# A change to a kernel

A Trainium2 kernel in Tile for eight cores. Each change is traced through the code before it is run; then its result is given, and at the end why.

## The reference

~~~python
import numpy as np
import jax
import jax.numpy as jnp
def _softmax(x, axis=-1):
    return jax.nn.softmax(x, axis=axis)
def _gelu(x):
    return jax.nn.gelu(x, approximate=True)
def _silu(x):
    return jax.nn.silu(x)
def _sigmoid(x):
    return jax.nn.sigmoid(x)
def _layernorm(x, axis=-1, eps=1e-05):
    m = jnp.mean(x, axis=axis, keepdims=True)
    v = jnp.var(x, axis=axis, keepdims=True)
    return (x - m) / jnp.sqrt(v + eps)
def _scatter_add(tgt, idx, src, axis=0):
    return tgt.at[idx].add(src)
def _segment_sum(src, seg, n):
    return jax.ops.segment_sum(src, seg, n)
kernel_name = 'mk_seq_preln_d1_jaxref_r8_dafdef'
def setup_float32(seed: int=0):
    np.random.seed(seed)
    _w = jnp.asarray
    def _L0_attn_setup():
        import jax, jax.numpy as jnp
        import numpy as np
        import math
        H = 16
        EPS = 1e-05
        key = jax.random.key(0)
        ks = jax.random.split(key, 4)
        B, T, D = (2, 256, 128)
        s = 1.0 / math.sqrt(D)
        return {'x': jax.random.normal(ks[0], (B, T, D), dtype=jnp.float32), 'ln_g': jnp.ones((D,), jnp.float32), 'ln_b': jnp.zeros((D,), jnp.float32), 'Wq': jax.random.normal(ks[1], (D, D), jnp.float32) * s, 'bq': jnp.zeros((D,), jnp.float32), 'Wk': jax.random.normal(ks[2], (D, D), jnp.float32) * s, 'bk': jnp.zeros((D,), jnp.float32), 'Wv': jax.random.normal(ks[3], (D, D), jnp.float32) * s, 'bv': jnp.zeros((D,), jnp.float32)}
    _L0_attn_in = _L0_attn_setup()
    def _L0_ffn_setup():
        import jax, jax.numpy as jnp
        import numpy as np
        B, T, C = (2, 128, 128)
        H = 512
        E_R, E_S, K = (8, 2, 2)
        def _rmsnorm(x, g):
            eps = jnp.finfo(x.dtype).eps
            return x * jax.lax.rsqrt(jnp.mean(x * x, axis=-1, keepdims=True) + eps) * g
        def _experts_mlp(x, g, W1, b1, W2, b2):
            xn = _rmsnorm(x, g)
            h = jnp.einsum('btc,ech->bteh', xn, W1) + b1
            h = jax.nn.gelu(h, approximate=False)
            return jnp.einsum('bteh,ehc->btec', h, W2) + b2
        key = jax.random.key(0)
        ks = jax.random.split(key, 12)
        s = 0.02
        return {'u': jax.random.normal(ks[0], (B, T, C), dtype=jnp.float32), 'g_shared': jnp.ones((C,), jnp.float32), 'W1_s': jax.random.normal(ks[1], (E_S, C, H), jnp.float32) * s, 'b1_s': jax.random.normal(ks[2], (E_S, H), jnp.float32) * s, 'W2_s': jax.random.normal(ks[3], (E_S, H, C), jnp.float32) * s, 'b2_s': jax.random.normal(ks[4], (E_S, C), jnp.float32) * s, 'g_routed': jnp.ones((C,), jnp.float32), 'W1_r': jax.random.normal(ks[5], (E_R, C, H), jnp.float32) * s, 'b1_r': jax.random.normal(ks[6], (E_R, H), jnp.float32) * s, 'W2_r': jax.random.normal(ks[7], (E_R, H, C), jnp.float32) * s, 'b2_r': jax.random.normal(ks[8], (E_R, C), jnp.float32) * s, 'centroids': jax.random.normal(ks[9], (C, E_R), jnp.float32) * s}
    _L0_ffn_in = _L0_ffn_setup()
    _d = {'L0_attn_x': _L0_attn_in['x'], 'L0_attn_ln_g': _L0_attn_in['ln_g'], 'L0_attn_ln_b': _L0_attn_in['ln_b'], 'L0_attn_Wq': _L0_attn_in['Wq'], 'L0_attn_bq': _L0_attn_in['bq'], 'L0_attn_Wk': _L0_attn_in['Wk'], 'L0_attn_bk': _L0_attn_in['bk'], 'L0_attn_Wv': _L0_attn_in['Wv'], 'L0_attn_bv': _L0_attn_in['bv'], 'L0_ffn_g_shared': _L0_ffn_in['g_shared'], 'L0_ffn_W1_s': _L0_ffn_in['W1_s'], 'L0_ffn_b1_s': _L0_ffn_in['b1_s'], 'L0_ffn_W2_s': _L0_ffn_in['W2_s'], 'L0_ffn_b2_s': _L0_ffn_in['b2_s'], 'L0_ffn_g_routed': _L0_ffn_in['g_routed'], 'L0_ffn_W1_r': _L0_ffn_in['W1_r'], 'L0_ffn_b1_r': _L0_ffn_in['b1_r'], 'L0_ffn_W2_r': _L0_ffn_in['W2_r'], 'L0_ffn_b2_r': _L0_ffn_in['b2_r'], 'L0_ffn_centroids': _L0_ffn_in['centroids']}
    _x0 = _d['L0_attn_x']
    _d['L0_attn_x'] = jax.random.normal(jax.random.fold_in(jax.random.key(0), 1), (4, 1024, 128), dtype=_x0.dtype)
    del _x0
    return _d
def reference_float32(L0_attn_x, L0_attn_ln_g, L0_attn_ln_b, L0_attn_Wq, L0_attn_bq, L0_attn_Wk, L0_attn_bk, L0_attn_Wv, L0_attn_bv, L0_ffn_g_shared, L0_ffn_W1_s, L0_ffn_b1_s, L0_ffn_W2_s, L0_ffn_b2_s, L0_ffn_g_routed, L0_ffn_W1_r, L0_ffn_b1_r, L0_ffn_W2_r, L0_ffn_b2_r, L0_ffn_centroids):
    def _L0_attn_ref(x, ln_g, ln_b, Wq, bq, Wk, bk, Wv, bv):
        import jax, jax.numpy as jnp
        import numpy as np
        import math
        H = 16
        EPS = 1e-05
        B, T, D = x.shape
        mu = jnp.mean(x, axis=-1, keepdims=True)
        var = jnp.mean(jnp.square(x - mu), axis=-1, keepdims=True)
        xn = (x - mu) * jax.lax.rsqrt(var + EPS) * ln_g + ln_b
        q = (xn @ Wq + bq).reshape(B, T, H, D // H)
        k = (xn @ Wk + bk).reshape(B, T, H, D // H)
        v = (xn @ Wv + bv).reshape(B, T, H, D // H)
        scale = 1.0 / math.sqrt(D // H)
        attn = jnp.einsum('bnhd,bmhd->bnmh', q, k) * scale
        w = jax.nn.softmax(attn, axis=2)
        y = jnp.einsum('bnmh,bmhd->bnhd', w, v).reshape(B, T, D)
        return y
    def _L0_ffn_ref(u, g_shared, W1_s, b1_s, W2_s, b2_s, g_routed, W1_r, b1_r, W2_r, b2_r, centroids):
        import jax, jax.numpy as jnp
        import numpy as np
        B, T, C = (2, 128, 128)
        H = 512
        E_R, E_S, K = (8, 2, 2)
        def _rmsnorm(x, g):
            eps = jnp.finfo(x.dtype).eps
            return x * jax.lax.rsqrt(jnp.mean(x * x, axis=-1, keepdims=True) + eps) * g
        def _experts_mlp(x, g, W1, b1, W2, b2):
            xn = _rmsnorm(x, g)
            h = jnp.einsum('btc,ech->bteh', xn, W1) + b1
            h = jax.nn.gelu(h, approximate=False)
            return jnp.einsum('bteh,ehc->btec', h, W2) + b2
        h_s = _experts_mlp(u, g_shared, W1_s, b1_s, W2_s, b2_s).sum(axis=-2)
        scores = jax.nn.sigmoid(u @ centroids)
        gpk, i_topk = jax.lax.top_k(scores, K)
        gk = gpk / scores.sum(axis=-1, keepdims=True)
        routed_all = _experts_mlp(u, g_routed, W1_r, b1_r, W2_r, b2_r)
        routed_topk = jnp.take_along_axis(routed_all, i_topk[..., None], axis=2)
        h_r = (gk[..., None] * routed_topk).sum(axis=-2)
        return u + h_s + h_r
    x = L0_attn_x
    x = x + _L0_attn_ref(_layernorm(x, axis=-1), L0_attn_ln_g, L0_attn_ln_b, L0_attn_Wq, L0_attn_bq, L0_attn_Wk, L0_attn_bk, L0_attn_Wv, L0_attn_bv)
    x = x + _L0_ffn_ref(_layernorm(x, axis=-1), L0_ffn_g_shared, L0_ffn_W1_s, L0_ffn_b1_s, L0_ffn_W2_s, L0_ffn_b2_s, L0_ffn_g_routed, L0_ffn_W1_r, L0_ffn_b1_r, L0_ffn_W2_r, L0_ffn_b2_r, L0_ffn_centroids)
    return x
_drawn_inputs = setup_float32
def setup_float32(seed=0):
    import zlib
    import numpy as np
    out = dict(_drawn_inputs(seed))
    spreads = {'L0_attn_ln_g': (1.0, 0.2),
     'L0_attn_ln_b': (0.0, 0.1),
     'L0_attn_bq': (0.0, 0.775),
     'L0_attn_bk': (0.0, 2.0),
     'L0_attn_bv': (0.0, 0.1),
     'L0_ffn_g_shared': (1.0, 0.6),
     'L0_ffn_g_routed': (1.0, 0.6)}
    factors = {'L0_ffn_b1_s': 22.048,
     'L0_ffn_b2_s': 4.134,
     'L0_ffn_W1_r': 8.0,
     'L0_ffn_b1_r': 8.0,
     'L0_ffn_W2_r': 8.0,
     'L0_ffn_b2_r': 26.892,
     'L0_ffn_centroids': 8.0}
    for name, (base, spread) in spreads.items():
        noise = np.random.default_rng([zlib.crc32(name.encode()), seed]).standard_normal(out[name].shape)
        drawn = base * np.exp(spread * noise) if base else spread * noise
        out[name] = jnp.asarray(drawn.astype(out[name].dtype))
    for name, factor in factors.items():
        out[name] = (out[name] * factor).astype(out[name].dtype)
    return out
def setup_inputs():
    return {k: jnp.asarray(v).astype(jnp.bfloat16) for k, v in setup_float32(0).items()}
def reference(**inputs):
    out = reference_float32(**{k: v.astype(jnp.float32) for k, v in inputs.items()})
    return jax.tree.map(lambda v: v.astype(jnp.bfloat16), out)
~~~

## The kernel

This version passes the check below.

~~~python
import concourse.bass as bass
from concourse import mybir
from concourse.masks import make_identity
F32 = mybir.dt.float32
FR = mybir.dt.float32r
BF16 = mybir.dt.bfloat16
I32 = mybir.dt.int32
U32 = mybir.dt.uint32
ALU = mybir.AluOpType
AF = mybir.ActivationFunctionType
AX = mybir.AxisListType
G = 4
WARM = 10
EG = 5
PRE = 4
FILL = (768, 512, 512)
SCALE = 1.0 / (8.0 ** 0.5)
L_LO, L_HI = 2.0 ** -60, 2.0 ** 100
EPS = 1e-5
RMS_EPS = 1.1920928955078125e-07
E_CONST = 2.718281828459045
def input_shard_spec():
    return {"L0_attn_x": (("core_a", "core_b"), None, None)}
def flat(ap):
    return ap.rearrange("p a b -> p (a b)")
def kernel(tc, ins, outs):
    nc = tc.nc
    with (
        tc.sbuf_pool(name="const", bufs=1) as cp,
        tc.sbuf_pool(name="work", bufs=1) as wp,
        tc.psum_pool(name="ps", bufs=1) as pp,
    ):
        with tc.manual_schedule():
            _body(tc, nc, ins, outs[0], cp, wp, pp)
def _body(tc, nc, ins, out, cp, wp, pp):
    x = ins["L0_attn_x"][0]
    pid = nc.partition_id()
    half = pid & 1
    DV, PO, AC, PE = nc.vector, nc.gpsimd, nc.scalar, nc.tensor
    x_sb = cp.tile([128, 8, 128], BF16, name="x_sb")
    xo_sb = cp.tile([128, 4, 128], BF16, name="xo_sb")
    wq_raw = cp.tile([128, 128], BF16, name="wq_raw")
    wk_raw = cp.tile([128, 128], BF16, name="wk_raw")
    wv = cp.tile([128, 128], BF16, name="wv")
    brow_raw = cp.tile([1, 2, 128], BF16, name="brow_raw")
    colb = cp.tile([128, 4], BF16, name="colb")
    g0b = cp.tile([128, 2], BF16, name="g0b")
    bv_bc = cp.tile([128, 128], BF16, name="bv_bc")
    w1 = cp.tile([128, 10, 512], BF16, name="w1")
    w1z = cp.tile([128, 10, 512], BF16, name="w1z")
    w1p = cp.tile([128, 10, 512], BF16, name="w1p")
    w2 = cp.tile([128, 10, 4, 128], BF16, name="w2")
    b2 = cp.tile([10, 128], BF16, name="b2")
    cent_b = cp.tile([128, 2, 8], BF16, name="cent_b")
    cent_d = cp.tile([128, 8], F32, name="cent_d")
    cent_hl = cp.tile([128, 2, 8], BF16, name="cent_hl")
    xr = x.rearrange("(t p) d -> p t d", p=128)
    nc.sync.dma_start(out=x_sb[:, 0:4, :], in_=xr[:, 0:4, :])
    nc.scalar.dma_start(out=x_sb[:, 4:8, :], in_=xr[:, 4:8, :])
    AC.preload_act_table_set("natural_log_exp_and_others")
    sy = nc.sync.dma_start
    sy(out=wk_raw[:], in_=ins["L0_attn_Wk"][:, :])
    sy(out=wq_raw[:], in_=ins["L0_attn_Wq"][:, :])
    sy(out=colb[:, 0:1], in_=ins["L0_attn_ln_g"][:, None])
    sy(out=colb[:, 1:2], in_=ins["L0_attn_ln_b"][:, None])
    sy(out=brow_raw[:, 0, :], in_=ins["L0_attn_bq"][None, :])
    sy(out=brow_raw[:, 1, :], in_=ins["L0_attn_bk"][None, :])
    sy(out=wv[:], in_=ins["L0_attn_Wv"][:, :])
    sy(out=bv_bc[:], in_=ins["L0_attn_bv"][None, :].broadcast_to([128, 128]))
    sy(out=colb[:, 2:3], in_=ins["L0_ffn_g_shared"][:, None])
    sy(out=colb[:, 3:4], in_=ins["L0_ffn_g_routed"][:, None])
    sy(out=g0b[:, 0:1], in_=ins["L0_ffn_g_shared"][None, 0:1].broadcast_to([128, 1]))
    sy(out=g0b[:, 1:2], in_=ins["L0_ffn_g_routed"][None, 0:1].broadcast_to([128, 1]))
    for nm, lo, hi in (("s", 0, 2), ("r", 2, 10)):
        a = ins["L0_ffn_W1_" + nm].rearrange("e c h -> c e h")
        sy(out=w1[1:128, lo:hi, :], in_=a[1:128, :, :])
        sy(out=w1[0:1, lo:hi, :], in_=ins["L0_ffn_b1_" + nm][None, :, :])
        sy(out=w1z[1:128, lo:hi, :], in_=a[0:1, :, :].broadcast_to([127, hi - lo, 512]))
    sy(
        out=xo_sb[:],
        in_=x[bass.ds(half * 512, 512), :].rearrange("(t p) d -> p t d", p=128),
    )
    sy(out=w2[:, 0:2, :, :], in_=ins["L0_ffn_W2_s"].rearrange("e (a p) c -> p e a c", p=128))
    sy(out=w2[:, 2:10, :, :], in_=ins["L0_ffn_W2_r"].rearrange("e (a p) c -> p e a c", p=128))
    sy(out=b2[0:8, :], in_=ins["L0_ffn_b2_r"][:, :])
    sy(out=b2[8:10, :], in_=ins["L0_ffn_b2_s"][:, :])
    sy(out=cent_b[:, 0, :], in_=ins["L0_ffn_centroids"][:, :])
    sy(out=cent_b[:, 1, :], in_=ins["L0_ffn_centroids"][0:1, :].broadcast_to([128, 8]))
    idb = cp.tile([128, 128], BF16, name="idb")
    idf = cp.tile([128, 128], F32, name="idf")
    idr = cp.tile([128, 128], FR, name="idr")
    wqp = cp.tile([128, 16, 32], FR, name="wqp")
    wkp = cp.tile([128, 16, 32], FR, name="wkp")
    wvr = cp.tile([128, 128], FR, name="wvr")
    brow = cp.tile([1, 2, 16, 32], BF16, name="brow")
    ones = cp.tile([1, 2], BF16, name="ones")
    col = cp.tile([128, 4], F32, name="col")
    g0f = cp.tile([128, 2], F32, name="g0f")
    qkb = cp.tile([128, 2, 4], F32, name="qkb")
    vaug = cp.tile([128, 8, 16, 32], BF16, name="vaug")
    lall = cp.tile([128, 2, 4, 2, 4], F32, name="lall")
    iota8 = cp.tile([128, 2, 8], F32, name="iota8")
    iota8i = cp.tile([128, 2, 8], I32, name="iota8i")
    expc = cp.tile([128, 16], F32, name="expc")
    mhalf = cp.tile([128, 2], F32, name="mhalf")
    ones2 = cp.tile([128, 2], F32, name="ones2")
    qp = cp.tile([128, G, 512], FR, name="qp")
    kp = cp.tile([128, G, 1024], FR, name="kp")
    xnT = cp.tile([128, 1024], FR, name="xnT")
    y_tok = cp.tile([128, 4, 128], F32, name="y_tok")
    flag = cp.tile([1, 1], I32, name="flag")
    warm = cp.tile([128, 512], BF16, name="warm")
    DV.memset(warm[:], 0.0)
    DV.memset(ones[:], 1.0)
    DV.memset(brow[:], 0.0)
    DV.memset(brow[:, 1, :, 8:9], 1.0)
    make_identity(nc, idb[:])
    PO.memset(wkp[:].bitcast(F32), 0.0)
    PO.memset(wqp[:].bitcast(F32), 0.0)
    make_identity(nc, idf[:])
    PO.memset(vaug[:, :, :, 9:32], 0.0)
    PO.memset(vaug[:, :, :, 8:9], 1.0)
    PO.memset(expc[:], E_CONST)
    PO.memset(w1z[0:1, :, :], 0.0)
    PO.memset(ones2[:], 1.0)
    PO.memset(mhalf[:], -0.5)
    PO.iota(iota8i[:], pattern=[[0, 2], [1, 8]], base=0, channel_multiplier=0)
    PO.tensor_copy(iota8[:], iota8i[:])
    z = wp.tile([128, 8, 128], FR, name="z")
    st1 = wp.tile([128, 8, 6], F32, name="st1")
    mv1 = wp.tile([128, 8, 2], F32, name="mv1")
    r1 = wp.tile([128, 8], F32, name="r1")
    nmr = wp.tile([128, 8], F32, name="nmr")
    def stats1(hh):
        sl = slice(4 * hh, 4 * hh + 4)
        for t in range(4 * hh, 4 * hh + 4):
            DV.bn_stats(st1[:, t, :], x_sb[:, t, :])
        for t in range(4 * hh, 4 * hh + 4):
            DV.bn_aggr(mv1[:, t, :], st1[:, t, :])
        DV.tensor_scalar(r1[:, sl], mv1[:, sl, 1], 1.0 + EPS, EPS * EPS, ALU.mult, ALU.add)
    def rstd1(hh):
        sl = slice(4 * hh, 4 * hh + 4)
        AC.activation(r1[:, sl], r1[:, sl], AF.Ln)
        AC.activation(r1[:, sl], r1[:, sl], AF.Exp, scale=-0.5)
    def z_act(t):
        AC.activation(z[:, t, :], x_sb[:, t, :], AF.Identity, scale=r1[:, t : t + 1], bias=nmr[:, t : t + 1])
    stats1(0)
    rstd1(0)
    for t in range(4, 8):
        DV.bn_stats(st1[:, t, :], x_sb[:, t, :])
    DV.scalar_tensor_tensor(nmr[:, 0:4], mv1[:, 0:4, 0], -1.0, r1[:, 0:4], ALU.mult, ALU.mult)
    z_act(0)
    for t in range(4, 8):
        DV.bn_aggr(mv1[:, t, :], st1[:, t, :])
    DV.tensor_scalar(r1[:, 4:8], mv1[:, 4:8, 1], 1.0 + EPS, EPS * EPS, ALU.mult, ALU.add)
    z_act(1)
    rstd1(1)
    z_act(2)
    z_act(3)
    DV.tensor_copy(idr[:], idb[:])
    DV.tensor_copy(col[:, 0:2], colb[:, 0:2])
    for t in (4, 5, 6, 7):
        DV.tensor_scalar(z[:, t, :], x_sb[:, t, :], mv1[:, t, 0:1], r1[:, t : t + 1], ALU.subtract, ALU.mult)
    for i in (1, 0):
        DV.tensor_copy(brow[:, i, :, 0:8], brow_raw[:, i, :].rearrange("p (h d) -> p h d", d=8))
    DV.tensor_copy(wkp[:, :, 0:8], wk_raw[:].rearrange("p (h d) -> p h d", d=8))
    DV.tensor_copy(wqp[:, :, 0:8], wq_raw[:].rearrange("p (h d) -> p h d", d=8))
    slot = [0]
    def stile():
        i = slot[0] = (slot[0] + 1) % 3
        return pp.tile([128, 2, 512], F32, name=f"s{i}", tag=f"s{i}", bufs=1, offset=4096 * i)
    def mtile(dt=F32):
        return pp.tile([128, 512 * 4 // mybir.dt.size(dt)], dt, name="m", tag="m", bufs=1, offset=12288)
    def ytile():
        return pp.tile([128, 512], F32, name="y", tag="y", bufs=1, offset=14336)
    def halves():
        i = slot[0] = (slot[0] + 1) % 3
        return [
            pp.tile([128, 512], F32, name=f"o{i}{c}", tag=f"o{i}{c}", bufs=1, offset=4096 * i + 2048 * c) for c in range(2)
        ]
    wps = stile()
    def idle(n, cols=512):
        for _ in range(n):
            PE.matmul(wps[:, 0, 0:cols], lhsT=warm[:, 0:128], rhs=warm[:, 0:cols], start=True, stop=True)
    idle(WARM)
    tx = halves()
    for t in range(8):
        PE.matmul(tx[t // 4][:, (t % 4) * 128 : (t % 4) * 128 + 128], lhsT=z[:, t, :], rhs=idr[:], start=True, stop=True)
        if 1 <= t < 6:
            idle(1, 256)
    bq = mtile()
    for i in range(2):
        for g in range(G):
            c = 2 * (4 * i + g)
            PE.matmul(bq[:, c : c + 2], lhsT=flat(brow[:, i, 4 * g : 4 * g + 4, :]), rhs=ones[:], start=True, stop=True)
    idle(2)
    AC.activation(xnT[:, 0:512], tx[0][:], AF.Identity, scale=col[:, 0:1], bias=col[:, 1:2])
    DV.tensor_scalar(xnT[:, 512:1024], tx[1][:], col[:, 0:1], col[:, 1:2], ALU.mult, ALU.add)
    DV.tensor_copy(
        qkb[:].rearrange("p i g -> p (i g)"), bq[:, 0:16].rearrange("p (k two) -> p k two", two=2)[:, :, 0]
    )
    def project(ps, g, i, lo, n, eng):
        wpad = (wqp, wkp)[i]
        dst = (qp, kp)[i][:, g, lo : lo + n]
        rhs = xnT[:, bass.ds(half * 512 + lo, n)] if i == 0 else xnT[:, lo : lo + n]
        PE.matmul(ps, lhsT=flat(wpad[:, 4 * g : 4 * g + 4, :]), rhs=rhs, start=True, stop=True)
        b = qkb[:, i, g : g + 1]
        if eng is AC:
            AC.activation(dst, ps, AF.Identity, bias=b)
        else:
            DV.tensor_scalar(dst, ps, b, None, ALU.add)
    def values(k):
        vp = (ytile, mtile)[k]()
        for u in range(4):
            t = 4 * k + u
            PE.matmul(vp[:, u * 128 : u * 128 + 128], lhsT=xnT[:, t * 128 : t * 128 + 128], rhs=wvr[:], start=True, stop=True)
        for u in range(0, 4, 2):
            t = 4 * k + u
            DV.tensor_tensor(
                vaug[:, t : t + 2, :, 0:8],
                vp[:, u * 128 : u * 128 + 256].rearrange("p (u h d) -> p u h d", u=2, d=8),
                bv_bc[:].rearrange("p (h d) -> p h d", d=8).unsqueeze(1).broadcast_to([128, 2, 16, 8]),
                ALU.add,
            )
    quads = [(hf, g, k) for hf in range(2) for g in range(G) for k in range(4)]
    NQ = len(quads)
    ptile = {}
    yt = {}
    def scores(q):
        hf, g, k = quads[q]
        s = [stile(), stile()]
        for u in range(2):
            kt = 2 * k + u
            for j in range(4):
                PE.matmul(
                    s[j // 2][:, j % 2, u * 256 : u * 256 + 256],
                    lhsT=kp[32 * j : 32 * j + 32, g, kt * 128 : kt * 128 + 128],
                    rhs=qp[32 * j : 32 * j + 32, g, hf * 256 : hf * 256 + 256],
                    start=True,
                    stop=True,
                    tile_position=(32 * j, 0),
                )
        p = wp.tile([128, 4, 512], BF16, name="p", tag="p", bufs=5)
        for c in range(2):
            AC.activation(p[:, 2 * c : 2 * c + 2, :], s[c][:], AF.Exp, scale=SCALE)
        ptile[q] = p
    def pad(q, fill, first):
        hf, g, k = quads[q]
        if (k == 0) == first:
            return
        for _ in range(fill // 128):
            PE.matmul(yt[hf, g][:, 0:128], lhsT=warm[:, 0:128], rhs=warm[:, 0:128], start=False, stop=False)
    def av(q):
        hf, g, k = quads[q]
        if k == 0:
            yt[hf, g] = ytile()
        for u in range(2):
            kt = 2 * k + u
            for j in range(4):
                PE.matmul(
                    yt[hf, g][32 * j : 32 * j + 32, 0:256],
                    lhsT=vaug[:, kt, 4 * g + j, :],
                    rhs=ptile[q][:, j, u * 256 : u * 256 + 256],
                    start=(kt == 0),
                    stop=(kt == 7),
                    tile_position=(0, 32 * j),
                )
        if k == 3:
            finish_a(hf, g)
    def finish_a(hf, g):
        yT = wp.tile([128, 256], F32, name="yT", tag="yT", bufs=2)
        DV.tensor_copy(yT[:], yt[hf, g][:, 0:256])
        yt[hf, g] = yT
    def finish_b(hf, g):
        yT = yt[hf, g]
        tp = mtile()
        for t in range(2):
            PE.transpose(tp[:, t * 128 : t * 128 + 128], yT[:, t * 128 : t * 128 + 128], idf[:])
        tv = tp[:, 0:256].rearrange("p (t j r) -> p t j r", t=2, r=32)
        lv = lall[:, hf, g, :, :]
        rc = wp.tile([128, 2, 4], F32, name="rc", tag="rc", bufs=2)
        DV.reciprocal(rc[:], tv[:, :, :, 8])
        dst = y_tok[:, 2 * hf : 2 * hf + 2, 32 * g : 32 * g + 32]
        DV.tensor_tensor(
            dst.rearrange("p t (j d) -> p t j d", d=8),
            tv[:, :, :, 0:8],
            rc[:].unsqueeze(3).broadcast_to([128, 2, 4, 8]),
            ALU.mult,
        )
        DV.tensor_copy(lv, tv[:, :, :, 8])
        if (hf, g) == (1, 3):
            verdict_a()
        DV.tensor_tensor(dst, dst, xo_sb[:, 2 * hf : 2 * hf + 2, 32 * g : 32 * g + 32], ALU.add)
    vd = {}
    def verdict_a():
        lf = lall[:].rearrange("p a b c d -> p (a b c d)")
        m = wp.tile([128, 64], F32, name="gm")
        mn = wp.tile([128, 1], F32, name="gmn")
        DV.tensor_single_scalar(m[:], lf, L_LO, ALU.is_ge)
        DV.scalar_tensor_tensor(m[:], lf, L_HI, m[:], ALU.is_le, ALU.mult)
        DV.tensor_reduce(mn[:], m[:], AX.X, ALU.min)
        vd[0] = mn
    def verdict_b():
        mn = vd[0]
        tot = mtile()
        PE.matmul(tot[0:1, 0:2], lhsT=mn[:], rhs=ones2[:], start=True, stop=True)
        vd[0] = tot
    def verdict_c():
        tot = vd[0]
        DV.tensor_single_scalar(flag[:], tot[0:1, 0:1], 127.5, ALU.is_ge)
    g0w = [False]
    def fold(e):
        k = 0 if e < 2 else 1
        if not g0w[0]:
            g0w[0] = True
            PO.tensor_copy(col[:, 2:4], colb[:, 2:4])
            PO.memset(col[0:1, 2:4], 1.0)
            PO.tensor_copy(g0f[:], g0b[:])
            PO.memset(un[:, :, 0:1], 1.0)
        PO.tensor_scalar(w1z[:, e, :], w1z[:, e, :], g0f[:, k : k + 1], None, ALU.mult)
    def fold_cent():
        PO.tensor_tensor(cent_d[:], cent_b[:, 0, :], cent_b[:, 1, :], ALU.subtract)
        PO.tensor_copy(cent_hl[:, 0, :], cent_d[:])
        PO.tensor_tensor(cent_hl[:, 1, :], cent_d[:], cent_hl[:, 0, :], ALU.subtract)
    def fold_b(e):
        k = 0 if e < 2 else 1
        DV.scalar_tensor_tensor(
            w1p[:, e, :], w1[:, e, :], col[:, 2 + k : 3 + k], w1z[:, e, :], ALU.mult, ALU.subtract
        )
    def shifted_attention():
        qf, kf = (a[:].rearrange("p g n -> p (g n)") for a in (qp, kp))
        vf = vaug[:].rearrange("p t h r -> p (t h r)")
        aug = cp.tile([128, 4, 32], F32, name="aug")
        ysum = cp.tile([128, 256], F32, name="ysum")
        kst = cp.tile([128, 1024], FR, name="kst")
        qst = cp.tile([128, 256], FR, name="qst")
        vst = cp.tile([128, 2, 128], BF16, name="vst")
        DV.memset(aug[:], 0.0)
        with tc.For_i(0, 4, 1) as g:
            with tc.For_i(0, 4, 1) as t:
                qs = bass.ds(g * 512 + t * 128, 128)
                DV.tensor_copy(kst[:], kf[:, bass.ds(g * 1024, 1024)])
                DV.tensor_copy(qst[:, 0:128], qf[:, qs])
                for j in range(4):
                    s = hpA[j % 2]
                    for c in range(2):
                        PE.matmul(
                            s[:, c, :],
                            lhsT=qst[32 * j : 32 * j + 32, 0:128],
                            rhs=kst[32 * j : 32 * j + 32, c * 512 : c * 512 + 512],
                            start=True, stop=True, tile_position=(32 * j, 0),
                        )
                    DV.tensor_reduce(aug[:, j, 8:9], s[:], AX.XY, ALU.max, negate=True)
                a = mtile()
                PE.transpose(a[:, 0:128], flat(aug[:]), idf[:])
                DV.tensor_tensor(qf[:, qs], qf[:, qs], a[:, 0:128], ALU.add)
        with tc.For_i(0, 2, 1) as hf:
            with tc.For_i(0, 4, 1) as g:
                DV.memset(ysum[:], 0.0)
                with tc.For_i(0, 4, 1) as k:
                    s = [hpA[0], hpA[1]]
                    p = wp.tile([128, 4, 512], BF16, name="p", tag="p", bufs=5)
                    y = oA[0]
                    DV.tensor_copy(kst[:, 0:256], kf[:, bass.ds(g * 1024 + k * 256, 256)])
                    DV.tensor_copy(qst[:], qf[:, bass.ds(g * 512 + hf * 256, 256)])
                    for u in range(2):
                        DV.tensor_copy(vst[:, u, :], vf[:, bass.ds(k * 1024 + u * 512 + g * 128, 128)])
                    for u in range(2):
                        for j in range(4):
                            PE.matmul(
                                s[j // 2][:, j % 2, u * 256 : u * 256 + 256],
                                lhsT=kst[32 * j : 32 * j + 32, u * 128 : u * 128 + 128],
                                rhs=qst[32 * j : 32 * j + 32, :],
                                start=True, stop=True, tile_position=(32 * j, 0),
                            )
                    for c in range(2):
                        AC.activation(p[:, 2 * c : 2 * c + 2, :], s[c][:], AF.Exp, scale=SCALE)
                    for u in range(2):
                        for j in range(4):
                            PE.matmul(
                                y[32 * j : 32 * j + 32, 0:256],
                                lhsT=vst[:, u, j * 32 : j * 32 + 32],
                                rhs=p[:, j, u * 256 : u * 256 + 256],
                                start=(u == 0), stop=(u == 1), tile_position=(0, 32 * j),
                            )
                    DV.tensor_tensor(ysum[:], ysum[:], y[:, 0:256], ALU.add)
                tp = mtile()
                for t in range(2):
                    PE.transpose(tp[:, t * 128 : t * 128 + 128], ysum[:, t * 128 : t * 128 + 128], idf[:])
                tv = tp[:, 0:256].rearrange("p (t j r) -> p t j r", t=2, r=32)
                rc = wp.tile([128, 2, 4], F32, name="rc", tag="rc", bufs=2)
                DV.reciprocal(rc[:], tv[:, :, :, 8])
                yn = wp.tile([128, 2, 32], F32, name="yn")
                DV.tensor_tensor(
                    yn[:].rearrange("p t (j d) -> p t j d", d=8),
                    tv[:, :, :, 0:8],
                    rc[:].unsqueeze(3).broadcast_to([128, 2, 4, 8]),
                    ALU.mult,
                )
                at2 = (slice(None), bass.ds(hf * 2, 2), bass.ds(g * 32, 32))
                DV.tensor_tensor(y_tok[at2], yn[:], xo_sb[at2], ALU.add)
    mv2 = wp.tile([128, 4, 2], F32, name="mv2")
    rr = wp.tile([128, 2, 2, 2], F32, name="rr")
    resw = wp.tile([128, 2, 2, 2], F32, name="resw")
    rrv = wp.tile([128, 2, 2, 2], F32, name="rrv")
    un = wp.tile([128, 4, 128], F32, name="un")
    uhT = wp.tile([128, 512], BF16, name="uhT")
    ulT = wp.tile([128, 512], BF16, name="ulT")
    gt = wp.tile([128, 4, 8], F32, name="gt")
    gT = wp.tile([10, 512], BF16, name="gT")
    acc = wp.tile([128, 4, 128], F32, name="acc")
    ob = wp.tile([128, 4, 128], BF16, name="ob")
    hA = wp.tile([128, 10, 4, 256], BF16, name="hA")
    def ln2(hf):
        st = wp.tile([128, 2, 6], F32, name="st2", tag="st2", bufs=2)
        for t in range(2):
            DV.bn_stats(st[:, t, :], y_tok[:, 2 * hf + t, :])
        for t in range(2):
            DV.bn_aggr(mv2[:, 2 * hf + t, :], st[:, t, :])
        var = mv2[:, 2 * hf : 2 * hf + 2, 1]
        DV.tensor_scalar(rrv[:, hf, 1, :], var, 1.0 + RMS_EPS, RMS_EPS * EPS, ALU.mult, ALU.add)
        DV.tensor_scalar(rrv[:, hf, 0, :], var, EPS, None, ALU.add)
        PO.tensor_tensor(rr[:, hf, 1, :], rrv[:, hf, 1, :], mhalf[:], ALU.pow)
    def ln2_c(hf):
        PO.tensor_tensor(rr[:, hf, 0, :], rrv[:, hf, 0, :], mhalf[:], ALU.pow)
    def ln2_b(hf):
        for t in range(2):
            tt = 2 * hf + t
            DV.tensor_scalar(
                un[:, tt, 1:128], y_tok[:, tt, 1:128], mv2[:, tt, 0:1], rr[:, hf, 1, t : t + 1], ALU.subtract, ALU.mult
            )
    def u_transpose(hf):
        up = mtile()
        for t in range(2):
            PE.transpose(up[:, t * 128 : t * 128 + 128], un[:, 2 * hf + t, :], idf[:])
        hs = slice(256 * hf, 256 * hf + 256)
        DV.tensor_copy(uhT[:, hs], up[:, 0:256])
        DV.tensor_tensor(ulT[:, hs], up[:, 0:256], uhT[:, hs], ALU.subtract)
    rt = {}
    rtile = {}
    def router1(hf):
        lgt = mtile()
        lg = lgt[:, 0:16].rearrange("p (t e) -> p t e", e=8)
        for t in range(2):
            ts = slice((2 * hf + t) * 128, (2 * hf + t) * 128 + 128)
            PE.matmul(lg[:, t, :], lhsT=uhT[:, ts], rhs=cent_hl[:, 0, :], start=True, stop=False)
            PE.matmul(lg[:, t, :], lhsT=uhT[:, ts], rhs=cent_hl[:, 1, :], start=False, stop=False)
            PE.matmul(lg[:, t, :], lhsT=ulT[:, ts], rhs=cent_hl[:, 0, :], start=False, stop=True)
        def w(name, shape, dt=F32):
            if (name, hf) not in rtile:
                rtile[name, hf] = cp.tile(shape, dt, name=f"{name}{hf}")
            return rtile[name, hf]
        r2i = w("r2i", [128, 2])
        DV.reciprocal(r2i[:], rr[:, hf, 1, :])
        DV.scalar_tensor_tensor(r2i[:], r2i[:], -1.0, rr[:, hf, 0, :], ALU.mult, ALU.mult)
        sc = w("sc", [128, 2, 8])
        DV.tensor_tensor(sc[:], lg, r2i[:].unsqueeze(2).broadcast_to([128, 2, 8]), ALU.mult)
        PO.tensor_tensor(sc[:], expc[:].rearrange("p (t e) -> p t e", e=8), sc[:], ALU.pow)
        rt[hf] = (w, sc)
    def router2_ops(hf):
        w, sc = rt[hf]
        ssum = w("ssum", [128, 2])
        m8 = w("m8", [128, 2, 8])
        i8 = w("i8", [128, 2, 8], U32)
        i2 = w("i2", [128, 2, 2])
        ma = w("ma", [128, 2, 8])
        mb = w("mb", [128, 2, 8])
        gb = w("gb", [128, 2, 10], BF16)
        PO.memset(gb[:, :, 8:10], 1.0)
        gth = gt[:, 2 * hf : 2 * hf + 2, :]
        rt[hf] = gb
        def b(ap):
            return ap.broadcast_to([128, 2, 8])
        return [
            lambda: DV.tensor_scalar(sc[:], sc[:], 1.0, None, ALU.add),
            lambda: DV.reciprocal(sc[:], sc[:]),
            lambda: (DV.tensor_reduce(ssum[:], sc[:], AX.X, ALU.add), DV.max(m8[:, 0, :], sc[:, 0, :])),
            lambda: (DV.reciprocal(ssum[:], ssum[:]), DV.max(m8[:, 1, :], sc[:, 1, :])),
            lambda: [DV.max_index(i8[:, t, :], m8[:, t, :], sc[:, t, :]) for t in range(2)],
            lambda: DV.tensor_copy(i2[:], i8[:, :, 0:2]),
            lambda: (
                PO.tensor_tensor(sc[:], sc[:], b(ssum[:].unsqueeze(2)), ALU.mult),
                DV.tensor_tensor(ma[:], iota8[:], b(i2[:, :, 0:1]), ALU.is_equal),
                DV.tensor_tensor(mb[:], iota8[:], b(i2[:, :, 1:2]), ALU.is_equal),
                PO.tensor_tensor(ma[:], ma[:], mb[:], ALU.add),
                PO.tensor_tensor(gth, sc[:], ma[:], ALU.mult),
                PO.tensor_copy(gb[:, :, 0:8], gth),
            ),
        ]
    def router2(hf):
        for f in router2_ops(hf):
            f()
    def router3(hf):
        gb = rt[hf]
        gp = mtile(BF16)
        for t in range(2):
            PE.transpose(gp[0:10, t * 128 : t * 128 + 128], gb[:, t, :], idb[:])
        DV.tensor_copy(gT[:, 256 * hf : 256 * hf + 256], gp[0:10, 0:256])
    def residual(hf):
        s1, s2 = (resw[:, hf, i, :] for i in range(2))
        tt = slice(2 * hf, 2 * hf + 2)
        DV.tensor_scalar(s1, rr[:, hf, 0, :], 1.0, None, ALU.add)
        DV.tensor_tensor(s2, rr[:, hf, 0, :], mv2[:, tt, 0], ALU.mult)
        for t in range(2):
            DV.tensor_scalar(
                acc[:, 2 * hf + t, :], y_tok[:, 2 * hf + t, :], s1[:, t : t + 1], s2[:, t : t + 1], ALU.mult, ALU.subtract
            )
    def up_a(e, a):
        hp = mtile()
        for u in range(2):
            PE.matmul(
                hp[:, u * 256 : u * 256 + 256], lhsT=w1p[:, e, (a + u) * 128 : (a + u) * 128 + 128], rhs=uhT[:, 0:256],
                start=True, stop=True,
            )
        DV.tensor_copy(hA[:, e, a : a + 2, :], hp[:].rearrange("p (u t) -> p u t", u=2))
    oflip = [0]
    obank = []
    def otile():
        n = oflip[0] = (oflip[0] + 1) % (4 if obank else 2)
        return (ytile, mtile)[n]() if n < 2 else obank[n - 2]
    def shared_mm(ov, h, t):
        for e in (0, 1):
            for a in range(4):
                PE.matmul(
                    ov, lhsT=h(e, a), rhs=w2[:, e, a, :], start=(e == 0 and a == 0), stop=(t >= 2 and e == 1 and a == 3)
                )
        if t < 2:
            bias_mm(ov, t, False)
    def bias_mm(ov, t, start=True):
        PE.matmul(ov, lhsT=gT[:, t * 128 : t * 128 + 128], rhs=b2[:], start=start, stop=True)
    def bias_b():
        o = otile()
        for t in (2, 3):
            bias_mm(o[:, (t - 2) * 128 : (t - 2) * 128 + 128], t)
        DV.tensor_tensor(acc[:, 2:4, :], acc[:, 2:4, :], o[:, 0:256].rearrange("p (t c) -> p t c", c=128), ALU.add)
    def routed_mm(ov, h, e):
        for a in range(4):
            PE.matmul(ov, lhsT=h(e, a), rhs=w2[:, e, a, :], start=(a == 0), stop=(a == 3))
    pending = []
    LAST_A, LAST_B = EG, 9
    DIRECT = [8, 9] + list(range(7, EG - 1, -1))
    def combine(ov, e, t):
        dst = ob if e == (LAST_A, LAST_B)[t // 2] else acc
        DV.scalar_tensor_tensor(dst[:, t, :], ov, gt[:, t, e - 2 : e - 1], acc[:, t, :], ALU.mult, ALU.add)
        for f in pending[:2]:
            f()
        del pending[:2]
    pj, pq = halves(), ytile()
    project(pj[0][:, 0:256], 0, 1, 0, 256, DV)
    project(pq[:, 0:256], 0, 0, 0, 256, AC)
    project(pj[1][:, 0:256], 0, 1, 256, 256, DV)
    idle(1)
    DV.tensor_copy(wvr[:], wv[:])
    hTA = [cp.tile([128, 4, 256], BF16, name=f"hTA{e}") for e in range(10)]
    def gelu_a(e):
        AC.activation(hTA[e][:], hA[:, e, :, :], AF.Gelu)
    def h_a(t):
        return lambda e, a: hTA[e][:, a, t * 128 : t * 128 + 128]
    oA = []
    def shared_a():
        if not oA:
            oA.append(obank[0])
        for t in range(2):
            shared_mm(oA[0][:, t * 128 : t * 128 + 128], h_a(t), t)
    def shared_a_add():
        DV.tensor_tensor(acc[:, 0:2, :], acc[:, 0:2, :], oA[0][:, 0:256].rearrange("p (t c) -> p t c", c=128), ALU.add)
    def down_mm(e, o):
        for t in range(2):
            routed_mm(o[:, t * 128 : t * 128 + 128], h_a(t), e)
    def down_a(e, o=None):
        if o is None:
            o = otile()
            down_mm(e, o)
        for t in range(2):
            combine(o[:, t * 128 : t * 128 + 128], e, t)
    def front():
        early, late = {}, {}
        ops = []
        def at(d, i, f):
            d.setdefault(i, []).append(f)
        def proj(g, i, lo, n, bank=mtile):
            return lambda: project(bank()[:, 0:n], g, i, lo, n, DV)
        at(late, 0, proj(0, 1, 512, 512))
        at(early, 1, lambda: values(0))
        at(late, 1, lambda: values(1))
        at(early, 2, proj(1, 0, 0, 256, ytile))
        at(late, 2, proj(1, 1, 0, 512))
        at(late, 3, proj(1, 1, 512, 512))
        at(late, 4, proj(2, 0, 0, 256))
        at(late, 5, proj(2, 1, 0, 512))
        at(late, 7, proj(2, 1, 512, 512))
        at(late, 8, proj(3, 0, 0, 256))
        at(late, 9, proj(3, 1, 0, 512))
        at(late, 11, proj(3, 1, 512, 512))
        for q, g in ((12, 0), (13, 1), (15, 2), (16, 3)):
            at(late, q, proj(g, 0, 256, 256))
        for e, q in enumerate((5, 6, 7, 8, 10, 11, 12, 13, 14, 15)):
            at(early, q - 2, lambda e=e: fold(e))
            at(late, q, lambda e=e: fold_b(e))
        for g in range(3):
            at(early, (7, 11, 14)[g], lambda g=g: finish_b(0, g))
            at(early, 16 + 4 * g + 6, lambda g=g: finish_b(1, g))
        at(early, 18, lambda: (finish_b(0, 3), ln2(0), ln2_c(0), ln2_b(0)))
        at(late, 17, fold_cent)
        at(early, 20, lambda: u_transpose(0))
        at(early, 21, lambda: router1(0))
        at(late, 20, lambda: residual(0))
        at(late, 23, lambda: ops.extend(router2_ops(0)))
        for q in range(24, 28):
            at(late, q, lambda: [ops.pop(0)() for _ in range(min(3, len(ops)))])
        at(early, 28, lambda: router3(0))
        ups = [(e, a) for e in range(EG) for a in (0, 2)]
        free = [q for q in range(21, NQ) if q % 4 != 2]
        slots = [(late, q) for q in free + [q for q in range(22, NQ) if q % 4 == 2] + [20]]
        slots = sorted(slots[: len(ups)], key=lambda v: v[1])
        for (d, q), (e, a) in zip(slots, ups):
            at(d, q, lambda e=e, a=a: up_a(e, a))
        for q in range(NQ):
            busy = sum(q in d for d in (early, late))
            fill = FILL[min(busy, 2)]
            scores(q)
            avs = [] if q < 3 else [q - 3] if q < 10 else [7, 8] if q == 10 else [q - 2]
            for n in avs[:1]:
                pad(n, fill, True)
            for fn in early.get(q, ()):
                fn()
            for n in avs:
                av(n)
            for n in avs[:1]:
                pad(n, fill, False)
            for fn in late.get(q, ()):
                fn()
        direct_mm(0)
        av(NQ - 2)
        direct_mm(1)
        av(NQ - 1)
        obank.extend(halves())
        keep(5)
        for e in range(PRE):
            gelu_a(e)
        finish_b(1, 3)
        keep(2)
        verdict_b()
        verdict_c()
        ln2(1)
        shared_a()
        down_mm(2, obank[1])
    def keep(n):
        for _ in range(n):
            PE.matmul(obank[1][:], lhsT=warm[:, 0:128], rhs=warm[:], start=True, stop=True)
    hpA = {}
    def direct_mm(n):
        e = DIRECT[n]
        if n not in hpA:
            hpA[n] = stile() if n < 2 else hpA[n - 2]
        for a in range(4):
            PE.matmul(
                hpA[n][:, a // 2, (a % 2) * 256 : (a % 2) * 256 + 256],
                lhsT=w1p[:, e, a * 128 : a * 128 + 128], rhs=uhT[:, 0:256], start=True, stop=True,
            )
    def direct_gelu(n):
        e = DIRECT[n]
        AC.activation(
            hTA[e][:].rearrange("p a t -> p (a t)"), hpA[n][:].rearrange("p b c -> p (b c)"), AF.Gelu
        )
    front()
    ok = nc.values_load(flag[0:1, 0:1], min_val=0, max_val=1)
    with tc.If(ok == 0, preferred_fallthrough_block=False):
        shifted_attention()
        ln2(0)
        ln2_c(0)
        ln2_b(0)
        u_transpose(0)
        router1(0)
        residual(0)
        router2(0)
        router3(0)
        w1f = w1p[:].rearrange("p e h -> p (e h)")
        hAf = hA[:].rearrange("p e a t -> p (e a t)")
        with tc.For_i(0, 2 * EG, 1) as i:
            hp = mtile()
            for u in range(2):
                PE.matmul(
                    hp[:, u * 256 : u * 256 + 256], lhsT=w1f[:, bass.ds(i * 256 + u * 128, 128)], rhs=uhT[:, 0:256],
                    start=True, stop=True,
                )
            DV.tensor_copy(hAf[:, bass.ds(i * 512, 512)], hp[:])
        for e in range(PRE):
            gelu_a(e)
        for n in (0, 1):
            direct_mm(n)
        shared_a()
        down_mm(2, obank[1])
        ln2(1)
    ev = [cp.tile([128, 8, n * 128], BF16, name=f"ev{k}") for k, n in enumerate((2, 1, 1))]
    jobs = [(t, (0, 1)) for t in (2, 3)] + [(t, (e, e + 1)) for t in (2, 3) for e in range(2, 10, 2)]
    hpB, hB = {}, {}
    def up_b(n):
        t, es = jobs[n]
        hpB[n] = hpA[(len(DIRECT) + n) % 2]
        for c, e in enumerate(es):
            for a in range(4):
                PE.matmul(
                    hpB[n][:, c, a * 128 : a * 128 + 128],
                    lhsT=w1p[:, e, a * 128 : a * 128 + 128],
                    rhs=uhT[:, t * 128 : t * 128 + 128],
                    start=True, stop=True,
                )
    def gelu_b(n):
        t, es = jobs[n]
        hs = wp.tile([128, 2, 512], BF16, name="hTB", tag="hTB", bufs=4)
        if n == len(jobs) - 1:
            for c in range(2):
                AC.activation(hs[:, c, :], hpB[n][:, c, :], AF.Gelu)
        else:
            AC.activation(hs[:], hpB[n][:], AF.Gelu)
        for c, e in enumerate(es):
            hB[t, e] = hs[:, c, :]
    def down_b(n):
        t, es = jobs[n]
        o = otile()
        def h(e, a):
            return hB[t, e][:, a * 128 : a * 128 + 128]
        if es[0] == 0:
            ov = o[:, 0:128]
            shared_mm(ov, h, t)
            DV.tensor_tensor(acc[:, t, :], acc[:, t, :], ov, ALU.add)
            return
        for c, e in enumerate(es):
            routed_mm(o[:, c * 128 : c * 128 + 128], h, e)
        for c, e in enumerate(es):
            combine(o[:, c * 128 : c * 128 + 128], e, t)
    with tc.collective(replica_groups=[list(range(8))], shared_outs=[v[:] for v in ev], sems=3) as cc:
        def send(k, tiles):
            src = ob[:, tiles[0] : tiles[-1] + 1, :].rearrange("p t c -> p (t c)")
            cc.remote_dma_broadcast_einops(ev[k][:], src, remote_sem=cc.sems[k], repeat="R p f -> S p R f")
        ln2_c(1)
        ln2_b(1)
        shared_a_add()
        u_transpose(1)
        nd = len(DIRECT)
        done = set()
        direct_gelu(0)
        direct_gelu(1)
        direct_mm(2)
        router1(1)
        for e in range(PRE, EG):
            gelu_a(e)
        down_a(2, obank[1])
        direct_mm(3) if nd > 3 else up_b(0)
        down_a(3)
        residual(1)
        order = DIRECT[0:2] + list(range(PRE, EG)) + DIRECT[2:]
        for n in range(2, nd):
            direct_gelu(n)
            m = n + 2
            if m >= nd and m - nd < 2 and (m > nd or nd > 3):
                up_b(m - nd)
            elif m < nd:
                direct_mm(m)
            k = order.index(DIRECT[n])
            todo = order[:k] if n < nd - 1 else order
            for e in [e for e in todo if e not in done]:
                done.add(e)
                down_a(e)
                if len(done) == 3:
                    pending.extend(router2_ops(1))
        send(0, (0, 1))
        for n in range(len(jobs)):
            gelu_b(n)
            if n + 2 < len(jobs):
                up_b(n + 2)
            down_b(n)
            if n == 2:
                router3(1)
            if n == 3:
                bias_b()
            if n == 5:
                send(1, (2,))
        send(2, (3,))
        for k in range(3):
            cc.wait_inc(cc.sems[k], 16, acquire=[ev[k][:]])
    ov = out[:, :, :].flatten().rearrange("(r t p d) -> p r t d", t=4, p=128, d=128)
    for k, n, t in ((0, 0, 0), (0, 1, 1), (1, 0, 2), (2, 0, 3)):
        eng = (nc.sync, nc.scalar)[t % 2]
        eng.dma_start(out=ov[:, :, t, :], in_=ev[k][:, :, n * 128 : n * 128 + 128])
~~~

## The check

Each version is built for the chip and then run in the instruction-level simulator with its race detector on. The run must end, and the outputs must be finite and agree with the reference within bounds. A version can fail by a data race, a semaphore race, a deadlock, NaN or inf, wrong values, a read of memory that it has not written, or a refusal by the build. The simulator fills memory that was never written with NaN and refuses most reads of bytes that still belong to an earlier tile. Tile gives a tile its slot at its first write; tiles of one tag take their slots in the order in which the code first writes them, while other ready work may be reordered; a deadlock over slots is found when the kernel is built. The race detector takes semaphore waits and drains, with what follows from them, as order. Queue order serves between TensorE's matmuls and transposes, except in the row-tile case below; on another engine it does not order a compute instruction's write after an earlier compute instruction's read, whatever the distance. It also counts as data races, when nothing orders them, two engines on one PSUM bank and 32-partition quadrant, reads included; two matmuls from different row tiles of one tiling mode into one bank and quadrant; and two Pool instructions in which different Q7 cores both read or both write the same 16 partitions, the cores being counted from each operand's start partition. A wait on an engine's compute instruction covers its earlier compute instructions. Most reads of SBUF or PSUM bytes last written under another tensor's name are refused, padding included.

## Change 1, to the kernel above

~~~diff
--- before.py
+++ after.py
@@ -11,8 +11,8 @@
 AX = mybir.AxisListType
 G = 4
 WARM = 10
-EG = 5
-PRE = 4
+EG = 7
+PRE = 5
 FILL = (768, 512, 512)
 SCALE = 1.0 / (8.0 ** 0.5)
 L_LO, L_HI = 2.0 ** -60, 2.0 ** 100
@@ -240,7 +240,7 @@
                     stop=True,
                     tile_position=(32 * j, 0),
                 )
-        p = wp.tile([128, 4, 512], BF16, name="p", tag="p", bufs=5)
+        p = wp.tile([128, 4, 512], BF16, name="p", tag="p", bufs=6)
         for c in range(2):
             AC.activation(p[:, 2 * c : 2 * c + 2, :], s[c][:], AF.Exp, scale=SCALE)
         ptile[q] = p
@@ -359,7 +359,7 @@
                 DV.memset(ysum[:], 0.0)
                 with tc.For_i(0, 4, 1) as k:
                     s = [hpA[0], hpA[1]]
-                    p = wp.tile([128, 4, 512], BF16, name="p", tag="p", bufs=5)
+                    p = wp.tile([128, 4, 512], BF16, name="p", tag="p", bufs=6)
                     y = oA[0]
                     DV.tensor_copy(kst[:, 0:256], kf[:, bass.ds(g * 1024 + k * 256, 256)])
                     DV.tensor_copy(qst[:], qf[:, bass.ds(g * 512 + hf * 256, 256)])
@@ -505,8 +505,10 @@
             DV.tensor_scalar(
                 acc[:, 2 * hf + t, :], y_tok[:, 2 * hf + t, :], s1[:, t : t + 1], s2[:, t : t + 1], ALU.mult, ALU.subtract
             )
-    def up_a(e, a):
-        hp = mtile()
+    def up_a(e, a, bank=mtile, fill=0):
+        hp = bank()
+        for _ in range(fill // 128):
+            PE.matmul(hp[:, 0:128], lhsT=warm[:, 0:128], rhs=warm[:, 0:128], start=True, stop=True)
         for u in range(2):
             PE.matmul(
                 hp[:, u * 256 : u * 256 + 256], lhsT=w1p[:, e, (a + u) * 128 : (a + u) * 128 + 128], rhs=uhT[:, 0:256],
@@ -556,7 +558,7 @@
         AC.activation(hTA[e][:], hA[:, e, :, :], AF.Gelu)
     def h_a(t):
         return lambda e, a: hTA[e][:, a, t * 128 : t * 128 + 128]
-    oA = []
+    oA, yA = [], []
     def shared_a():
         if not oA:
             oA.append(obank[0])
@@ -610,16 +612,23 @@
             at(late, q, lambda: [ops.pop(0)() for _ in range(min(3, len(ops)))])
         at(early, 28, lambda: router3(0))
         ups = [(e, a) for e in range(EG) for a in (0, 2)]
-        free = [q for q in range(21, NQ) if q % 4 != 2]
-        slots = [(late, q) for q in free + [q for q in range(22, NQ) if q % 4 == 2] + [20]]
-        slots = sorted(slots[: len(ups)], key=lambda v: v[1])
-        for (d, q), (e, a) in zip(slots, ups):
-            at(d, q, lambda e=e, a=a: up_a(e, a))
+        slots = [(late, q, mtile, 0) for q in range(21, NQ) if q % 4 != 2]
+        slots += [(late, q, ytile, 512) for q in (22, 26, 30)] + [(early, q, ytile, 256) for q in (23, 27, 31)]
+        slots.sort(key=lambda v: 2 * v[1] + (v[0] is late))
+        for (d, q, bank, fill), (e, a) in zip(slots, ups):
+            at(d, q, lambda e=e, a=a, bank=bank, fill=fill: up_a(e, a, bank, fill))
+        def up_pad(fill):
+            y = ytile()
+            for _ in range(fill // 128):
+                PE.matmul(y[:, 0:128], lhsT=warm[:, 0:128], rhs=warm[:, 0:128], start=True, stop=True)
         for q in range(NQ):
             busy = sum(q in d for d in (early, late))
             fill = FILL[min(busy, 2)]
             scores(q)
-            avs = [] if q < 3 else [q - 3] if q < 10 else [7, 8] if q == 10 else [q - 2]
+            if q < 18:
+                avs = [] if q < 3 else [q - 3] if q < 10 else [7, 8] if q == 10 else [q - 2]
+            else:
+                avs = [[q - 4, q - 3], [q - 3, q - 2], [], []][q % 4] if q >= 20 else []
             for n in avs[:1]:
                 pad(n, fill, True)
             for fn in early.get(q, ()):
@@ -628,23 +637,29 @@
                 av(n)
             for n in avs[:1]:
                 pad(n, fill, False)
+            if q in (18, 19):
+                up_pad(512)
             for fn in late.get(q, ()):
                 fn()
+        av(NQ - 4)
+        av(NQ - 3)
         direct_mm(0)
         av(NQ - 2)
         direct_mm(1)
         av(NQ - 1)
         obank.extend(halves())
-        keep(5)
+        yA.append(ytile())
+        keep(4)
         for e in range(PRE):
             gelu_a(e)
         finish_b(1, 3)
-        keep(2)
+        keep(1)
+        shared_a()
         verdict_b()
         verdict_c()
         ln2(1)
-        shared_a()
         down_mm(2, obank[1])
+        down_mm(3, yA[0])
     def keep(n):
         for _ in range(n):
             PE.matmul(obank[1][:], lhsT=warm[:, 0:128], rhs=warm[:], start=True, stop=True)
@@ -691,6 +706,7 @@
             direct_mm(n)
         shared_a()
         down_mm(2, obank[1])
+        down_mm(3, yA[0])
         ln2(1)
     ev = [cp.tile([128, 8, n * 128], BF16, name=f"ev{k}") for k, n in enumerate((2, 1, 1))]
     jobs = [(t, (0, 1)) for t in (2, 3)] + [(t, (e, e + 1)) for t in (2, 3) for e in range(2, 10, 2)]
@@ -748,7 +764,8 @@
             gelu_a(e)
         down_a(2, obank[1])
         direct_mm(3) if nd > 3 else up_b(0)
-        down_a(3)
+        down_a(3, yA[0])
+        oflip[0] = 0
         residual(1)
         order = DIRECT[0:2] + list(range(PRE, EG)) + DIRECT[2:]
         for n in range(2, nd):
~~~

### Trace

1. The diff, in order.
- `EG = 7`, `PRE = 5`: alters `DIRECT`, `LAST_A`, the `ups` list, the fallback trip count and `order`.
- `p` gets `bufs=6` at both of its sites: tag `p`, SBUF.
- `up_a` takes `bank` and `fill`: PSUM banks `m` or `y`.
- `yA` list: a held `y` tile.
- The `slots` list uses `ytile` at late 22, 26, 30 and early 23, 27, 31. `up_pad` writes `y` at q = 18 and 19.
- The `avs` table changes from q = 18, with a new tail of four `av` calls. `keep` counts drop, `shared_a` moves ahead of the verdict, and `down_mm(3, yA[0])` is added.
- The fallback gets `down_mm(3, yA[0])`.
- The collective gets `down_a(3, yA[0])` and `oflip[0] = 0`.

2. Constants. `DIRECT = [8, 9] + list(range(7, EG - 1, -1))` gives [8, 9, 7], so `nd` = 3. `LAST_A` = 7. `ups` has 14 entries for experts 0 to 6. The mtile slots from 21 with q % 4 != 2 are 21, 23, 24, 25, 27, 28, 29, 31, which is 8. The ytile slots add 6, so 14 match 14 and `zip` drops nothing.

3. Space. `p` grows by 4*512*2 = 4096 bytes per partition. The large terms are w1, w1z, w1p 30720; w2 10240; vaug 8192; qp and kp 24576; p 24576; hA 20480; hTA 20480; ev 8192; hTB 8192. Together with all the smaller tiles the total is about 200200 bytes. The Trainium skill's SBUF page gives about 208 KiB (212992 bytes) usable, so it fits with roughly 12 KiB left.

4. Are all `av` calls made once and in order? For q < 18 the last is q = 17, av(15). q = 18 and 19 have none. q = 20: 16, 17. q = 21: 18, 19. q = 22, 23: none. q = 24: 20, 21. q = 25: 22, 23. q = 28: 24, 25. q = 29: 26, 27. The tail adds 28, 29, 30, 31. Every quad occurs once. At most p16 to p20 are live when `scores(20)` issues, five against six buffers. p20 takes the slot of p14, whose `av` was issued at q = 16, so no slot cycle forms.

5. Does `up_a` on `ytile` land while an attention sum is open in the single `y` buffer? Sum (1,0) opens at av(16), q = 20, and `finish_a` copies it at av(19), q = 21. The `y` uses at late 22 and early 23 follow, and sum (1,1) opens at q = 24. The same holds for 26/27 and 30/31, and sum (1,3) opens at av(28) after the loop. `up_pad` at 18 and 19 follows the `finish_a` of av(15) at 17. Each next tenant waits for a copy already ahead in the Vector queue. No overlap and no cycle.

6. `pad` with the paired list. At q = 20, n = 16 and k = 0: `if (k == 0) == first: return` skips the early call, and the late one adds zeros with `start=False` after av(16) and av(17). At q = 21, n = 18 and k = 2: zeros are added before av(18), and the late call returns, so it never touches `yt` after `finish_a` replaced it with SBUF. PSUM's written bits are set by then in columns 0:128 of all four quadrants, so the sum is unharmed.

7. `finish_b(1, g)` at early 22, 26, 30 needs `finish_a` at 21, 25, 29. These precede it. The fill in `up_a` writes columns 0:128 with `start=True`, then the real matmuls overwrite 0:256 and 256:512 with `start=True`. TensorE writes land in issue order, per the Trainium skill's PSUM page, so the copied values are right.

8. The tail. `yA.append(ytile())` follows av(31), whose `finish_a` releases `y`. No later `ytile()` is written before `down_a(3, yA[0])` reads it. `gelu_a(3)` precedes `down_mm(3, yA[0])`. `shared_a` needs `gT[:, 0:256]`, written by `router3(0)` at q = 28, and hTA[0] and hTA[1]. `keep(1)` writes obank[1] before `down_mm(2, obank[1])` overwrites it. The fallback refills yA[0] after its own gelus, and its loop of `2 * EG` = 14 trips covers experts 0 to 6 of hA.

9. PSUM in the collective. `up_b(0)` takes `hpA[(3 + 0) % 2]` = hpA[1], already read by `direct_gelu(1)`. `direct_mm(2)` uses hpA[0]. At n = 2, m = 4, so m - nd = 1 and `up_b(1)` writes hpA[0] after `direct_gelu(2)`. After `oflip[0] = 0`, otile yields mtile, obank[0], obank[1], ytile. obank[0] was drained by `shared_a_add`, obank[1] by `down_a(2, obank[1])`, and the `y` bank by `down_a(3, yA[0])`. These close.

10. Does every routed expert 2 to 9 reach `combine` for token tiles 0 and 1? `down_a(2, obank[1])` and `down_a(3, yA[0])` cover 2 and 3. `order = DIRECT[0:2] + list(range(PRE, EG)) + DIRECT[2:]` is [8, 9] + [5, 6] + [7]. The only trip is n = 2 = nd - 1, so `todo = order`, and `down_a` runs for 8, 9, 5, 6, 7. Expert 4 is absent. With the old values, PRE = 4 and EG = 5 gave [8, 9, 4, 7, 6, 5], which included it.

11. Could expert 4 be added elsewhere? `gelu_a(4)` now runs in front because `range(PRE)` reaches 4, but hTA[4] is read only through `down_mm`. The fixed calls name only 2 and 3, `shared_a` uses 0 and 1, and `down_b` handles tiles 2 and 3. So `combine(..., 4, 0)` and `combine(..., 4, 1)` never run. The bias b2 for it still enters through gT, but its product gt[:, t, 2] times h·W2 is missing.

12. Effect. Gates are zero outside the top two of eight, so about a quarter of tokens in tiles 0 and 1 lose a term. W1_r and W2_r have spread 0.16, so the expert's output is around 3 per element, and a gate of one score over the sum of eight is above 1/8. The lost term is some tenths per element, far past bf16 rounding. The accumulator is still finite: residual(0) seeds it, and expert 7 equals `LAST_A` and comes last, so `ob` is fully written.

13. Other order check: `len(done) == 3` occurs after expert 5, then experts 6 and 7 make four combines, which pop up to 8 and so all 7 router ops. `gt` for tiles 2 and 3 and `gb` are ready before `router3(1)`. No stale read or hang.

14. Weighing: PSUM tenancy, p buffers, space and the router schedule all close. The omission of expert 4 in step 10 is certain on every schedule and leaves finite outputs. The forecast is a run that ends with wrong values in the first two token tiles of each core.

Verdict before the run: it gives wrong values (chance of passing: 3 in 100).

### Result

The version gave wrong values.

~~~text
AssertionError: relative error 1.731719e-01 > 2e-2
assert 0.17317191418651826 < 0.02
~~~

## Trying a fix

Step 10 found this fault. The relative error 1.731719e-01 against the bound 2e-2 fits the missing `down_a(4)`: `order` starts its staged experts at `PRE`, now 5, while fixed calls end at expert 3. The list has to start at 4, independent of how many gelus run early.

~~~diff
--- before.py
+++ after.py
@@ -768,5 +768,5 @@
         oflip[0] = 0
         residual(1)
-        order = DIRECT[0:2] + list(range(PRE, EG)) + DIRECT[2:]
+        order = DIRECT[0:2] + list(range(4, EG)) + DIRECT[2:]
         for n in range(2, nd):
             direct_gelu(n)
~~~

`order` becomes [8, 9, 4, 5, 6, 7], so with the fixed calls for 2 and 3 every routed expert reaches both tiles once, and expert 7 still writes `ob` last. `gelu_a(4)` already runs in front and in the fallback. The router list joins `pending` after expert 4, and six later combines have room for its seven entries. The bank rotation gains one tenant whose predecessors are read. A second wrong value hidden by the first is the remaining risk. Chance of passing: 92 in 100.

The patched version passed the check.

The run confirms that starting the list at 4 restores the missing product; the patched version was not run on a chip. The patch cures the fault. It adds no ordering beyond the bank and queue waits of one more `down_a`, and gives up no part of the change: `EG`, `PRE`, the six `p` buffers and the early `down_mm(3, yA[0])` stay. The literal 4 must follow any later change of the fixed calls.

## Why change 1 failed

For token tiles 0 and 1 each routed expert must reach `combine` through `down_a` exactly once. That is decided by the union of the literal calls and `order`, not by which gelus or up-projections have run: `hTA[4]` was filled, but nothing multiplied it by `w2[:, 4]`.

Before the change, `PRE = 4` protected these lines only because it equalled the first expert after the literal calls.

A chip would be harmed too: the failing program itself contains no instruction that adds the term. That was not run.

The trace in hindsight. The forecast was right. Steps 10 and 11 decided it, and both hold.

Step 12 is off in its estimate: "around 3 per element". With weight spread 0.16 and gains spread 0.6, the pre-activation spread is near 2.6, GELU's rms near 1.8, and 0.16 times the square root of 512 is about 3.6, giving roughly 6.5. With a gate near 0.2 the lost term is about 1, not "some tenths". The conclusion only gets stronger.

Step 5 says too much with "Each next tenant waits for a copy already ahead in the Vector queue": no engine reads the two `up_pad` tiles, so the tenant after each of them waits only for TensorE's own writes. Its finding of no overlap and no cycle stands.

The patched version passed with the space, the slots, the six `p` buffers and the moved `av` calls unchanged, so the doubts on them are settled for the simulator.

To carry over. When a change moves the constant that splits experts between precomputed and later work, list every expert against the accumulate calls, because a prefix handled by literal calls (`down_a` of 2 and 3) does not follow the constant: a raised constant leaves experts out, and a lowered one adds them twice.
